# A change to a kernel

A Trainium2 kernel in raw Bass. Each change is traced through the code before it is run; then its result is given, and at the end why.

## The inputs

From the reference program:

~~~python
kernel_name = 'mk_xattn_ffn_d1_seqx_r4_42dba7'
~~~

The reference program's inputs, by name, type and shape:

~~~text
x: float32 [4, 512, 512]
ctx_2048: float32 [4, 512, 512]
L0_xattn_q_w: float32 [512, 2048]
L0_xattn_q_b: float32 [2048]
L0_xattn_k_w: float32 [512, 2048]
L0_xattn_k_b: float32 [2048]
L0_xattn_v_w: float32 [512, 2048]
L0_xattn_v_b: float32 [2048]
L0_xattn_ki_w: float32 [512, 2048]
L0_xattn_ki_b: float32 [2048]
L0_xattn_vi_w: float32 [512, 2048]
L0_xattn_vi_b: float32 [2048]
L0_xattn_o_w: float32 [2048, 512]
L0_xattn_o_b: float32 [512]
L0_xattn_nq_s: float32 [2048]
L0_xattn_nkt_s: float32 [2048]
L0_xattn_nki_s: float32 [2048]
L0_ffn_w1: float32 [1408, 512]
L0_ffn_w2: float32 [512, 1408]
L0_ffn_w3: float32 [1408, 512]
~~~

## The kernel

This version passes the check below. Parts that the changes do not touch are left out, as marked.

~~~python
from contextlib import ExitStack
import concourse.bass as bass
from concourse import mybir
ALU = mybir.AluOpType
ACT = mybir.ActivationFunctionType
F32 = mybir.dt.float32
F16 = mybir.dt.float16
BF16 = mybir.dt.bfloat16
U32 = mybir.dt.uint32
AX = mybir.AxisListType
RMAX = bass.bass_isa.ReduceOp.max
RADD = bass.bass_isa.ReduceOp.add
P = 128
NB, S, D = 4, 512, 512
H, DH = 16, 128
INNER = H * DH
N_IMG = 257
NT = S // P
# ... lines 19 to 25 left out
NU = H * NT
EPS_RMS, EPS_LN, EPS_Q = 1e-6, 1e-5, 1e-5
SX = 1024.0
SP_ = 4096.0
# ... lines 30 to 35 left out
GROUPS = ((0, N_IMG), (N_IMG, S))
def build(nc, x, ctx_in, q_w, q_b, k_w, k_b, v_w, v_b, ki_w, ki_b, vi_w, vi_b, o_w, o_b,
          nq_s, nkt_s, nki_s, w1, w2, w3, out):
    ctx = ExitStack()
    with ctx:
        def sb(name, shape, dt):
            return ctx.enter_context(nc.sbuf_tensor(name, shape, dt))
# ... lines 43 to 50 left out
        qt = sb("qt", [P, 2, H, S], F16)
        kt = sb("kt", [P, 2, H, S], F16)
        vt = sb("vt", [P, 2, NT, INNER], F16)
        ws = sb("ws", [P, 4, 2, NK, 512], F16)
        xc = sb("xc", [P, 2, 2, NK, S], F16)
        xt = xc[:, 0]
        ct = xc[:, 1]
        buf = sb("buf", [P, 8, 512], F32)
        bufa = buf[:, 0:4, :]
        bufb = buf[:, 4:8, :]
        pt = sb("pt", [P, 2, 2 * NT, S], F16)
        wide = sb("wide", [P, 4, 512], F32)
        p16 = wide[:, :, :].bitcast(F16)
        rtmp = wide[:, 1:4, :]
        cl_rows = wide[0:NB, 0, :]
        xres = sb("xres", [P, NT, D], F32)
        acc_q = sb("acc_q", [P, 512], F32)
        vrow = acc_q[0:NB, :]
        acc_k = sb("acc_k", [P, 512], F32)
        rob = sb("rob", [P, 2, 512], F32)
        rkb = rob[:, 0, :]
        obb = rob[:, 1, :]
        junk = rob[:, :, :].bitcast(BF16)
        ob_row = sb("ob_row", [1, 512], F32)
        ident = sb("ident", [P, P], F32)
        ones = sb("ones", [P, P], F32)
        identb = sb("identb", [P, P], BF16)
        unmagic = sb("unmagic", [P, 1], F32)
        magic = sb("magic", [P, 1], F32)
        par_rows = buf[:, 7, 0:P]
        par = sb("par", [P, 8, H], F32)
        bvo = sb("bvo", [P, H], F32)
        clf = sb("clf", [P, NK * NB], F32)
        clt = sb("clt", [P, 2, NK * NB], F16)
        csc = sb("csc", [P, 2], F32)
        csv = sb("csv", [P, NC], F32)
        stat = sb("stat", [P, 28], F32)
        astat = sb("astat", [P, 28], F32)
        fb = sb("fb", [P, 28], F32)
        uw = sb("uw", [P, 28], F32)
        sw = sb("sw", [P, 28], F32)
        wmx = sb("wmx", [P, 4], F32)
        mx = sb("mx", [P, 24], F32)
        amx = sb("amx", [P, 24], F32)
        msc = sb("msc", [P, 3], F32)
        isc = sb("isc", [P, 3], F32)
        pfn = sb("pfn", [P, 3], F32)
        sc = sb("sc", [P, 24], F32)
        gsc = sb("gsc", [P, 5], F32)
        nuw = sb("nuw", [P, 3, H], F32)
        nb = sb("nb", [P, 3, H], F32)
        sqs = sb("sqs", [P, 3, NC], F32)
        svs = sb("svs", [P, NC, 2], F32)
        sos = sb("sos", [P, 2, 2], F32)
        avec = sb("avec", [P, 3, H], F32)
        bvec = sb("bvec", [P, 3, H], F32)
        bvs = sb("bvs", [P, 2, H], F16)
        bsc = sb("bsc", [P, 2], F32)
        bso = sb("bso", [P, 2, 2], F32)
        lnst = sb("lnst", [P, NT, 6], F32)
        lnag = sb("lnag", [P, NT, 2], F32)
        lnr = sb("lnr", [P, 4, NT], F32)
        rest = sb("rest", [P, NT, 6], F32)
        lnm = sb("lnm", [P, TILES, 2], F32)
        lnf = sb("lnf", [P, 5, TILES], F32)
        rq = sb("rq", [P, 4, NT], F32)
        fmx = sb("fmx", [P, 6], F32)
        ffac = sb("ffac", [P, 3, TILES], F32)
        fhs = sb("fhs", [P, 2], F32)
        smax = sb("smax", [P, 8, 2], F32)
# ... lines 121 to 126 stand in the diff
        vt_flat = vt[:, :, :, :].rearrange("p a t n -> p (a t n)")
        vt_raw = vt_flat.bitcast(F32)
        pt_flat = pt[:, :, :, :].rearrange("p a t s -> p (a t s)")
        UNIT = [halves(vt_raw[:, j * 2048:(j + 1) * 2048]) for j in range(4)]
        UNIT.append(halves(xres[:, :, :].rearrange("p t n -> p (t n)")))
        UNIT.append(halves(wide[:, :, :].rearrange("p t n -> p (t n)")))
        def head_unit(buf_, c):
            return buf_[:, :, c * HC:(c + 1) * HC, :].bitcast(F32).rearrange("p a h s -> p a (h s)")
        c_rows = [vt_raw[:, 0:2048].rearrange("p (t n) -> p t n", t=NT),
                  vt_raw[:, 6144:8192].rearrange("p (t n) -> p t n", t=NT)]
        def c_raw(b):
            return c_rows[min(b, 1)]
        x_kt = head_unit(kt, 0).rearrange("p a (t n) -> p a t n", t=2)
        def x_tile(b, t):
            return x_kt[:, t // 2, t % 2, :] if b else c_rows[1][:, t, :]
        def x_loaded(b):
            return 16 + 32 * b
        f_raw = vt_raw[:, 0:NK * F]
        f_tern = pt_flat.bitcast(BF16)[:, 0:NK * F]
        f_turned = vt_flat.bitcast(BF16)[:, 0:NK * F]
        fw = kt[:, :, :, :].rearrange("p a h s -> p (a h s)").bitcast(BF16)
        xall = vt_raw.rearrange("p (t n) -> p t n", t=TILES)
        qf = qt[:, :, :, :].rearrange("p a h s -> p (a h s)")
        fo = [0]
        def carve(cols, dt):
            n = cols * (2 if dt == F32 else 1)
            v = qf[:, fo[0]:fo[0] + n].bitcast(dt)
            fo[0] += n
            return v
        x_first = xc[:, 0].rearrange("p a k n -> p (a k n)").bitcast(F32).rearrange("p (t n) -> p t n", t=NT)
        w1t = fw[:, 0:NK * F]
        w2t = ws[:, :, :, :, :].rearrange("p s a k n -> p (s a k n)").bitcast(BF16)[:, 0:NK * F]
        w3t = fw[:, NK * F:2 * NK * F]
        f_x = buf[:, 0, :]
        f_xr = buf[:, 1, :]
        f_xq = buf[:, 2, 0:256].bitcast(BF16)
        f_xqt = buf[:, 2, 256:512].bitcast(BF16)
        f_sg = carve(F, F32)
        f_h = carve(F, F32)
        f_h2 = carve(F, F32)
        f_hq = carve(F, BF16)
        f_hqt = carve(F, BF16)
        f_y = carve(512, F32)
        f_d = wide[:, 0, :]
        psum = pb("psum", [P, 8, 512])
        bank = [psum[:, i, :] for i in range(8)]
        c_bank = [bank[5], bank[6], bank[7], bank[4]]
        def x_bank(b, k):
            return bank[k % 3] if b else c_bank[k]
        s_const = sem("constants_made")
        s_identb = sem("bf16_identity_made")
        s_rawl = [sem(f"raw_chunk_loaded_in_unit{i}") for i in range(6)]
        s_qraw = [sem(f"q_w_chunk{c}_loaded") for c in range(NC)]
        s_kraw = [sem(f"k_w_chunk{c}_loaded") for c in range(NC)]
        s_par = sem("parameter_rows_loaded")
        s_clr = sem("last_image_keys_loaded")
        s_part = sem("parameters_transposed")
        s_parc = sem("parameters_kept")
        s_pmx = sem("parameter_maxima_made")
        s_pamx = sem("parameter_maxima_reduced")
        s_clm = sem("last_image_keys_maximum_made")
        s_obl = sem("o_bias_loaded")
        s_obm = sem("o_bias_multiplied")
        s_obr = sem("o_bias_row_summed")
# ... lines 191 to 238 left out
        s_exp = sem("exponentials_made")
        s_rec = sem("sums_inverted")
        s_srp = sem("inverted_sums_scaled")
        s_phi = sem("probabilities_of_image_high_made")
        s_pht = sem("probabilities_of_text_high_made")
# ... lines 244 to 356 left out
        LAG_MAX, LAG_REC, LAG_LOW = 1, 2, 4
# ... lines 358 to 413 left out
        def _(sp):
# ... lines 415 to 533 left out
                sp.wait_ge(s_ssq, 2 * b + 1)
                load_row(b, 0)
                sp.wait_ge(s_qk, 32 * b + 32)
                load(WV, 1)
                load(WVI, 1)
            def load_row(b, c):
                if b == 1 and c == 0:
                    sp.wait_ge(s_vls, 16 * NC)
                sp.wait_ge(s_rlo, 4 * b + c)
                sp.dma_start(vrow[0:1, :], v_last[b:b + 1, c * 512:(c + 1) * 512]).then_inc(s_vll, 16)
            def store_rows(c):
                sp.wait_ge(s_vle, c + 1)
                sp.dma_start(v_last[:, c * 512:(c + 1) * 512], vrow).then_inc(s_vls, 16)
            def row(b, c):
                if b == 0:
                    store_rows(c)
                elif c:
                    load_row(b, c)
            def core(b):
                for u in range(NU):
                    n = NU * b + u
                    if u == 0:
                        row(b, 0)
                    if u == 1:
                        row(b, 1)
                    if u == 7:
                        row(b, 2)
                    if u == 15:
                        row(b, 3)
                    if u == 36 and b < NB - 1:
                        sp.wait_ge(s_smm, NU * b + 16)
                        load_x_raw(b + 1)
                    h, i = u // NT, u % NT
                    if i == 0:
                        wait(sp, s_pv, H * b + h - 1)
                    sp.wait_ge(s_plo, n + 1)
                    sp.dma_start_transpose(pt[:, h % 2, :, i * P:(i + 1) * P], p16[:, n % 4, :])\
                      .then_inc(s_pt[n % 8], 16)
            for b in range(NB):
                if b == 0:
                    first_head()
                else:
                    head(b)
                core(b)
            xall_b = xall.rearrange("p (b t) n -> p b t n", b=NB)
            x_mid_b = x_mid.rearrange("b p t n -> p b t n")
            sp.dma_start(x_first, x_mid_b[:, 0]).then_inc(s_xfirst, 16)
            sp.wait_ge(s_raw, NB * NU)
            sp.dma_start(w1t, ffn_t[0, :, :]).then_inc(s_fw[0], 16)
            sp.dma_start(w3t, ffn_t[1, :, :]).then_inc(s_fw[1], 16)
            sp.wait_ge(s_op, 16 * NB - 8)
            sp.dma_start(w2t, ffn_t[2, :, :]).then_inc(s_fw[2], 16)
            sp.wait_ge(s_pv, NB * H)
            sp.dma_start(xall_b[:, 0], x_mid_b[:, 0]).then_inc(s_xall[0], 16)
            sp.dma_start(xall_b[:, 1:NB - 1], x_mid_b[:, 1:NB - 1]).then_inc(s_xall[1], 16)
            sp.wait_ge(s_lnm, 8 * NB)
            sp.dma_start(xall_b[:, NB - 1], xres[:, :, :]).then_inc(s_xall[2], 16)
            with sp.Fori(0, TILES) as t:
                rwait(sp, s_fy, t + 1 + CR1)
                sp.dma_start(out_view[bass.ds(t, 1)].rearrange("t p n -> (t p) n"), f_y).then_inc(s_fout, 16)
            sp.wait_ge(s_fout, 16 * TILES + 1)
        @block.gpsimd
        def _(pool):
            pool.memset(ident[:, :], 0.0).then_inc(s_const, 1)
# ... lines 598 to 603 stand in the diff
            pool.wait_ge(s_const, 3)
            pool.tensor_copy(identb[:, :], ident[:, :]).then_inc(s_identb, 1)
            for s, n in ((s_fout, CR1), (s_fxr, CR1), (s_fxq, CR1), (s_fy, CR1)):
                pool.sem_inc(s, n)
            def context_max(b):
                pool.wait_ge(s_cmx, b + 1)
                pool.partition_all_reduce(amx[:, 17:18], mx[:, 17:18], P, RMAX).then_inc(s_camx, 1)
            def statistics(c0, c1, op):
                pool.partition_all_reduce(astat[:, c0:c1], stat[:, c0:c1], P, op).then_inc(s_arq, 1)
            def qk_high(b, ph, j):
                n = 32 * b + 16 * ph + j
                pool.wait_ge(s_qkt, n + 1)
                if ph and j % 2:
                    pool.wait_ge(s_ktc, 8 * b + j // 2 + 1)
                pool.tensor_copy((qt, kt)[ph][:, 0, j, :], bufa[:, j % 4, :]).then_inc(s_qkh, 1)
            def add_bias(b):
                pool.wait_ge(s_xres, 16 * b + 16)
                for t in range(NT):
                    pool.tensor_tensor(xres[:, t, :], xres[:, t, :], obb, ALU.add).then_inc(s_xob, 1)
            def head(b):
                for j in range(H):
                    qk_high(b, 0, j)
                    if j == 2:
                        context_max(b)
                    if j == 5 and b:
                        pool.wait_ge(s_fsum, b)
                        pool.partition_all_reduce(amx[:, b - 1:b], mx[:, b - 1:b], P, RADD).then_inc(s_famx, 1)
                    if b == 0 and j == 7:
                        pool.wait_ge(s_dst, 4)
                        statistics(4, 8, RMAX)
                    if b == 0 and j == 11:
                        pool.wait_ge(s_dst, 8)
                        statistics(8, 12, RMAX)
                if b == 0:
                    pool.wait_ge(s_ast, 6)
                    statistics(20, 22, RADD)
                for j in range(H):
                    qk_high(b, 1, j)
                    if b == 0 and j == 7:
                        pool.wait_ge(s_ast, 8)
                        statistics(24, 26, RADD)
                    if b == 0 and j == 11:
                        pool.wait_ge(s_ast, 12)
                        statistics(12, 16, RADD)
                if b == 0:
                    pool.wait_ge(s_ast, 16)
                    statistics(16, 20, RADD)
                else:
                    add_bias(b)
            def core(b):
                for s in range(NU + LAG_REC):
                    u = s - LAG_MAX
                    if 0 <= u < NU:
                        n = NU * b + u
                        pool.wait_ge(s_raw, n + 1)
                        pool.tensor_scalar(snmax[:, n % 8, :], smax[:, n % 8, :], -1.0, None, ALU.mult)\
                            .then_inc(s_rdy, 1)
# ... lines 661 to 673 stand in the diff
                    add_bias(0)
            pool.wait_ge(s_ast, 4)
            statistics(0, 4, RADD)
            pool.wait_ge(s_pmx, 1)
            pool.partition_all_reduce(amx[:, 9:17], mx[:, 9:17], P, RMAX).then_inc(s_pamx, 1)
            pool.wait_ge(s_clm, 1)
            pool.partition_all_reduce(amx[:, 23:24], mx[:, 23:24], P, RMAX).then_inc(s_pamx, 1)
            for b in range(NB):
                head(b)
                core(b)
            def x_quant(t):
                rwait(pool, s_fa, (t + 1) * FA_PER)
                rwait(pool, s_fxq, t + CR1)
                pool.tensor_scalar(f_xr, f_x, fhs[:, 0:1], MAGIC, ALU.mult, ALU.add).then_inc(s_fxr, 1)
                rwait(pool, s_fxr, t * 2 + 1 + CR1)
                pool.tensor_scalar(f_xr, f_xr, MAGIC + 127.0, MAGIC - 128.0, ALU.min, ALU.max).then_inc(s_fxr, 1)
                rwait(pool, s_fxr, t * 2 + 2 + CR1)
                rwait(pool, s_fxe, t + CR1)
                pool.tensor_scalar(f_xq, f_xr, MAGIC, None, ALU.subtract).then_inc(s_fxq, 1)
            def final(t):
                rwait(pool, s_fyr, t + 1 + CR1)
                rwait(pool, s_fout, 16 * t + CR1)
                pool.tensor_tensor(f_y, f_d, xrow(t), ALU.add).then_inc(s_fy, 1)
            def body(t):
                if inside(t - 3):
                    final(t - 3)
                if inside(t + 2):
                    x_quant(t + 2)
            x_quant(0)
            x_quant(1)
            ffn_tiles(pool, body)
        @block.scalar
        def _(act):
            for s, n in ((s_fxe, CR1), (s_he, CR1), (s_hq, CR1), (s_fyr, CR1)):
                act.sem_inc(s, n)
            for v in range(8):
                act.dma_start(par_rows[v * H:(v + 1) * H, :],
# ... lines 711 to 717 stand in the diff
                col = STAT_COL[w, c]
                act.wait_ge(loaded, value)
                wait(act, s_ast, n_ast[0])
                act.activation(halves(junk.rearrange("p a n -> p (a n)")), chunk, ACT.Square, scale=2.0 ** -20,
                               accum_out=stat[:, col:col + 1]).then_inc(s_ast, 1)
                n_ast[0] += 1
            def split_high(n):
                w, c, t = SPLITS[n]
                chunk, loaded, value = source(w, c)
                act.wait_ge(loaded, value)
                act.wait_ge(s_sw, SW_OF[w, c])
                before = [e[2] for e in SPLITS[:n]].count(t)
                if before:
                    act.wait_ge(s_wst[t], 16 * before)
                if n in SPLIT_FREE:
                    act.wait_ge(s_qk, SPLIT_FREE[n])
                col = STAT_COL[w, c]
                act.activation(split_target(n, 0), chunk, ACT.Identity, scale=sw[:, col:col + 1]).then_inc(s_whi, 1)
            def x_high(b):
                for k in range(NK):
                    act.wait_ge(s_itr, b * 8 + k + 1)
                    act.activation(xt[:, 0, k, :], x_bank(b, k), ACT.Identity, scale=SX).then_inc(s_ihi, 1)
            def context_high(b):
                act.wait_ge(s_ccs, b + 1)
                for k in range(NK):
                    act.wait_ge(s_itr, b * 8 + 4 + k + 1)
                    act.activation(ct[:, 0, k, :], c_bank[k], ACT.Identity, scale=sc[:, 0:1]).then_inc(s_ihi, 1)
            def layernorm_root(b):
                act.wait_ge(s_lvar, b + 1)
                act.activation(lnr[:, 0, :], lnag[:, :, 1], ACT.Sqrt).then_inc(s_sql, 1)
            def q_tile(b, j):
                n, i, c = 32 * b + j, j % 4, j // HC
                act.wait_ge(s_qk, n + 1)
                wait(act, s_qkl, n - 3)
                act.activation(bufa[:, i, :], bank[i], ACT.Identity, scale=avec[:, 0, j:j + 1],
                               bias=bvec[:, 0, j:j + 1]).then_inc(s_qkt, 1)
                wait(act, s_acc, n - 3)
                act.activation(bufb[:, i, :], bank[i], ACT.Square, scale=sqs[:, 0, c:c + 1],
                               bias=par[:, V_QB, j:j + 1]).then_inc(s_qks, 1)
            def k_tile(b, j):
                n, i, c = 32 * b + 16 + j, j % 4, j // HC
                act.wait_ge(s_qk, n + 1)
                act.wait_ge(s_qkl, n - 3)
                if j % 2:
                    act.wait_ge(s_ktc, 8 * b + j // 2 + 1)
                    act.activation(bufa[:, i, 0:N_IMG], bank[i][:, 0:N_IMG], ACT.Identity,
                                   scale=avec[:, 2, j:j + 1], bias=bvec[:, 2, j:j + 1]).then_inc(s_qkt, 1)
                else:
                    act.activation(bufa[:, i, 0:N_IMG], bank[i][:, 0:N_IMG], ACT.Identity,
                                   scale=avec[:, 2, j:j + 1], bias=bvec[:, 2, j:j + 1])
                    act.activation(bufa[:, i, N_IMG:S], bank[i][:, N_IMG:S], ACT.Identity,
                                   scale=avec[:, 1, j:j + 1], bias=bvec[:, 1, j:j + 1]).then_inc(s_qkt, 1)
                act.wait_ge(s_acc, n - 3)
                act.activation(bufb[:, i, 0:N_IMG], bank[i][:, 0:N_IMG], ACT.Square,
                               scale=sqs[:, 2, c:c + 1], bias=par[:, V_KIB, j:j + 1])
                act.activation(bufb[:, i, N_IMG:S], bank[i][:, N_IMG:S], ACT.Square,
                               scale=sqs[:, 1, c:c + 1], bias=par[:, V_KB, j:j + 1]).then_inc(s_qks, 1)
            def head(b):
                if b == 0:
                    split_high(0)
                    split_high(1)
                    act.wait_ge(s_scq, 1)
                else:
                    act.wait_ge(s_plo, NU * b)
# ... lines 782 to 874 left out
            def core(b):
# ... lines 876 to 884 left out
                for s in range(N_SLOTS):
                    u = s - LAG_MAX
                    if 0 <= u < NU:
                        n = NU * b + u
                        act.wait_ge(s_rdy, n + 1)
                        for k, (c0, c1) in enumerate(GROUPS):
                            e = act.activation(buf[:, n % 8, c0:c1], buf[:, n % 8, c0:c1], ACT.Exp,
                                               bias=snmax[:, n % 8, k:k + 1], accum_out=ssum[:, n % 8, k:k + 1])
                        e.then_inc(s_exp, 1)
                    weights(b, s)
                    u = s - LAG_REC
                    if 0 <= u < NU:
                        n = NU * b + u
                        act.wait_ge(s_srp, n + 1)
                        if n >= 4:
                            act.wait_ge(s_pt[(n - 4) % 8], 16 * ((n - 4) // 8 + 1))
                        act.activation(p16[:, n % 4, 0:N_IMG], buf[:, n % 8, 0:N_IMG], ACT.Copy,
                                       scale=srp[:, n % 8, 0:1]).then_inc(s_phi, 1)
# ... lines 903 to 924 left out
            def ffn_start():
# ... lines 926 to 928 left out
                act.wait_ge(s_plo, NB * NU)
# ... lines 930 to 992 left out
        def _(dve):
# ... lines 994 to 1001 left out
            def layernorm_statistics(b):
# ... lines 1003 to 1009 left out
                dve.tensor_scalar(lnag[:, :, 1], lnag[:, :, 1], EPS_LN, None, ALU.add).then_inc(s_lvar, 1)
            def layernorm(b):
                dve.wait_ge(s_sql, b + 1)
                step(dve.reciprocal(lnr[:, 1, :], lnr[:, 0, :]))
                step(dve.tensor_tensor(lnr[:, 2, :], lnr[:, 1, :], lnr[:, 1, :], ALU.mult))
                step(dve.tensor_tensor(lnr[:, 2, :], lnr[:, 2, :], lnag[:, :, 1], ALU.mult))
                step(dve.tensor_scalar(lnr[:, 2, :], lnr[:, 2, :], -0.5, 1.5, ALU.mult, ALU.add))
# ... lines 1017 to 1029 left out
            def context_scale(b):
# ... lines 1031 to 1035 left out
                dve.reciprocal(sc[:, 0:1], sc[:, 9:10]).then_inc(s_ccs, 1)
# ... lines 1037 to 1049 left out
            def weight_scales(k, c0, c1, squares):
# ... lines 1051 to 1060 left out
                dve.reciprocal(sw[:, c0:c1], u).then_inc(s_sw, 1)
# ... lines 1062 to 1070 left out
            def q_scales():
# ... lines 1072 to 1075 left out
                step(dve.tensor_scalar(sc[:, 12:13], wmx[:, 0:1], ROOT_D, B(V_QB), ALU.mult, ALU.add))
# ... lines 1077 to 1079 left out
                step(dve.reciprocal(gsc[:, 0:1], sc[:, 12:13]))
# ... lines 1081 to 1099 left out
            def k_scales(b):
# ... lines 1101 to 1103 left out
                step(dve.tensor_scalar(sc[:, 13:14], wmx[:, 1:2], sc[:, 19:20], B(V_KB), ALU.mult, ALU.add))
                step(dve.tensor_scalar(sc[:, 14:15], wmx[:, 2:3], sc[:, 19:20], B(V_KIB), ALU.mult, ALU.add))
# ... lines 1106 to 1109 left out
                step(dve.reciprocal(gsc[:, 1:3], sc[:, 13:15]))
# ... lines 1111 to 1116 left out
            def v_scales(b):
                step(dve.tensor_scalar(sc[:, 15:16], wmx[:, 3:4], amx[:, 18:19], ROOT_D, ALU.mult, ALU.mult))
                step(dve.tensor_scalar(sc[:, 20:21], sc[:, 15:16], 2.0, B(V_VB), ALU.mult, ALU.add))
                step(dve.tensor_scalar(sc[:, 16:17], sc[:, 20:21], B(V_VIB), None, ALU.add))
# ... lines 1121 to 1123 left out
                step(dve.reciprocal(gsc[:, 3:5], sc[:, 15:17]))
                for t in range(2):
                    step(dve.tensor_scalar(svs[:, :, t], uwg[:, :, t], gsc[:, 3:4], sc[:, 9:10], ALU.mult, ALU.mult))
                step(dve.tensor_scalar(sc[:, 7:8], sc[:, 15:16], gsc[:, 4:5], 1.0 / SP_, ALU.mult, ALU.mult))
                dve.tensor_scalar(sos[:, :, :], uwg[:, 0:2, 2:4], sc[:, 16:17], None, ALU.mult).then_inc(s_scv, 1)
                dve.wait_ge(s_scv, b + 1)
            def v_constants():
                step(dve.tensor_reduce(wmx[:, 3:4], fbg[:, :, 0:2], AX.XY, ALU.max))
                step(dve.tensor_scalar(bsc[:, 0:1], amx[:, 12:13], amx[:, 13:14], TINY, ALU.add, ALU.max))
# ... lines 1133 to 1135 left out
                step(dve.reciprocal(bsc[:, 1:2], bsc[:, 0:1]))
# ... lines 1137 to 1145 left out
                step(dve.reciprocal(csc[:, 1:2], csc[:, 0:1]))
# ... lines 1147 to 1158 left out
            def ternary_scale(b):
# ... lines 1160 to 1162 left out
                dve.reciprocal(isc[:, w:w + 1], msc[:, w:w + 1]).then_inc(s_fsc, 1)
            def ternary(b):
                dve.wait_ge(s_frnd, b)
                dve.tensor_scalar(f_tern, f_raw, -MAGIC, 1.0, ALU.add, ALU.min).then_inc(s_tern, 1)
                dve.wait_ge(s_tern, 2 * b - 1)
                dve.tensor_scalar(f_tern, f_tern, -1.0, None, ALU.max).then_inc(s_tern, 1)
            def qk_low(b, ph, j):
# ... lines 1170 to 1175 left out
                dve.tensor_tensor(acc[:, :], acc[:, :], bufb[:, i, :], ALU.add).then_inc(s_acc, 1)
            def text_keys(b, j):
# ... lines 1178 to 1180 left out
                dve.tensor_scalar(bufa[:, i, N_IMG:S], bank[i][:, N_IMG:S], avec[:, 1, j:j + 1], bvec[:, 1, j:j + 1],
                                  ALU.mult, ALU.add).then_inc(s_ktc, 1)
            def q_norm_sum(b):
                dve.wait_ge(s_ssq, 2 * b + 1)
                dve.tensor_scalar(rq[:, 0, :], bank[4][:, 0:NT], 1.0 / INNER, EPS_RMS, ALU.mult, ALU.add)\
                   .then_inc(s_ssr, 1)
            def q_norm(b):
                dve.wait_ge(s_sqn, 2 * b + 1)
                step(dve.reciprocal(rq[:, 2, :], rq[:, 1, :]))
                step(dve.tensor_tensor(rq[:, 3, :], rq[:, 2, :], rq[:, 2, :], ALU.mult))
                step(dve.tensor_tensor(rq[:, 3, :], rq[:, 3, :], rq[:, 0, :], ALU.mult))
                step(dve.tensor_scalar(rq[:, 3, :], rq[:, 3, :], -0.5, 1.5, ALU.mult, ALU.add))
                step(dve.tensor_tensor(rq[:, 2, :], rq[:, 3, :], rq[:, 2, :], ALU.mult))
                step(dve.tensor_scalar(rq[:, 2, :], rq[:, 2, :], sc[:, 12:13], float(DH) ** -0.5, ALU.mult, ALU.mult))
            def k_norm(b):
                dve.wait_ge(s_ssq, 2 * b + 2)
                dve.tensor_scalar(rtmp[:, 0, :], bank[4], 1.0 / INNER, EPS_RMS, ALU.mult, ALU.add).then_inc(s_ssr, 1)
                dve.wait_ge(s_sqn, 2 * b + 2)
                step(dve.reciprocal(rkb, rtmp[:, 1, :]))
                step(dve.tensor_tensor(rtmp[:, 2, :], rkb, rkb, ALU.mult))
                step(dve.tensor_tensor(rtmp[:, 2, :], rtmp[:, 2, :], rtmp[:, 0, :], ALU.mult))
                step(dve.tensor_scalar(rtmp[:, 2, :], rtmp[:, 2, :], -0.5, 1.5, ALU.mult, ALU.add))
# ... lines 1203 to 1263 left out
                            v_constants()
                            v_scales(0)
                        for n in AFTER_K[c]:
                            split_low(n)
                k_norm(b)
            def v_low(b, c, i):
                n = 16 * b + 4 * c + i
                dve.wait_ge(s_vhi, n + 1)
                cs = svs[:, c, 0:1] if i in (2, 3) else svs[:, c, 1:2]
                high, low = (vt[:, a, i, c * 512:(c + 1) * 512] for a in range(2))
                dve.scalar_tensor_tensor(out=low, in0=job_bank(b, ("v", c, i)), scalar=cs, in1=high, op0=ALU.mult,
                                         op1=ALU.subtract).then_inc(s_vlo, 1)
            def row_low(b, c):
                dve.wait_ge(s_rhi, 4 * b + c + 1)
                dve.wait_ge(s_vlo, 16 * b + 4 * c + 3)
                high, low = (vt[0:1, a, 2, c * 512:(c + 1) * 512] for a in range(2))
                dve.scalar_tensor_tensor(out=low, in0=vrow[0:1, :], scalar=gsc[0:1, 3:4], in1=high, op0=ALU.mult,
                                         op1=ALU.subtract).then_inc(s_rlo, 1)
            def bias_row(b, g):
                dve.wait_ge(s_obl, 16)
                dve.wait_ge(s_obm, g + 1)
                wait(dve, s_obr, g)
                dve.scalar_tensor_tensor(out=ob_row[0:1, :], in0=job_bank(b, ("r", g, 0))[0:1, :],
                                         scalar=bso[0:1, g // 2, g % 2:g % 2 + 1], in1=ob_row[0:1, :], op0=ALU.mult,
                                         op1=ALU.add).then_inc(s_obr, 1)
            def bias_spread(b):
                dve.wait_ge(s_obm, NC + 1)
                dve.tensor_copy(obb, job_bank(b, ("s", 0, 0))).then_inc(s_obb, 1)
            def output_part(b, g, i):
                n = 16 * b + 4 * g + i
                dve.wait_ge(s_op, n + 1)
                if b == 0 and g < NC - 1:
                    dve.wait_ge(s_xres, 16)
                else:
                    dve.wait_ge(s_xob, 4 * b + 4)
                if g:
                    dve.wait_ge(s_res, n - 3)
                dve.scalar_tensor_tensor(out=xres[:, i, :], in0=job_bank(b, ("o", g, i)),
                                         scalar=sos[:, g // 2, g % 2:g % 2 + 1], in1=xres[:, i, :], op0=ALU.mult,
                                         op1=ALU.add).then_inc(s_res, 1)
            def job_read(b, job):
                for kind, g, _ in whole_before(b, job):
                    if kind == "r":
                        bias_row(b, g)
                    if kind == "s":
                        bias_spread(b)
                kind, c, i = job
                if kind == "v":
                    v_low(b, c, i)
                    if i == NT - 1:
                        row_low(b, c)
                else:
                    output_part(b, c, i)
            def core(b):
                for job in JOBS[1][:EARLY_JOBS]:
                    job_read(b, job)
                for s in range(N_SLOTS):
                    u = s - LAG_MAX
                    if 0 <= u < NU:
                        n = NU * b + u
                        dve.wait_ge(s_smm, n + 1)
                        wait(dve, s_plo, n - 7)
                        for k, (c0, c1) in enumerate(GROUPS):
                            ins = dve.tensor_tensor_reduce(out=buf[:, n % 8, c0:c1], in0=bank[n % 3][:, c0:c1],
                                                           in1=rkb[:, c0:c1], scale=rq[:, 2, u % NT:u % NT + 1],
                                                           scalar=-3.0e38, op0=ALU.mult, op1=ALU.max,
                                                           accum_out=smax[:, n % 8, k:k + 1])
                        ins.then_inc(s_raw, 1)
# ... lines 1332 to 1339 stand in the diff
                        dve.wait_ge(s_phi, n + 1)
                        dve.wait_ge(s_pht, n + 1)
                        for k, (c0, c1) in enumerate(GROUPS):
                            ins = dve.scalar_tensor_tensor(out=p16[:, n % 4, S + c0:S + c1], in0=buf[:, n % 8, c0:c1],
                                                           scalar=srp[:, n % 8, k:k + 1], in1=p16[:, n % 4, c0:c1],
                                                           op0=ALU.mult, op1=ALU.subtract)
                        ins.then_inc(s_plo, 1)
                    for job in ended_in(s - 1):
                        job_read(b, job)
                    if s >= LAG_OLOW and (s - LAG_OLOW) % NT == 0:
                        h = (s - LAG_OLOW) // NT
                        if h < H:
                            dve.wait_ge(s_ohi, H * b + h + 1)
                            dve.scalar_tensor_tensor(out=qt[:, 1, h, :], in0=bank[3 + h % 2], scalar=sc[:, 7:8],
                                                     in1=qt[:, 0, h, :], op0=ALU.mult, op1=ALU.subtract)\
                               .then_inc(s_olo, 1)
                    if b < NB - 1 and s == STATS_SLOT:
                        layernorm_statistics(b + 1)
                        dve.wait_ge(s_rlo, 4 * b + 4)
                        step(dve.memset(acc_q[:, :], 0.0))
                    if b < NB - 1 and s == XN_SLOT:
                        layernorm(b + 1)
                    if b == NB - 1 and s == FFN_SLOT + 1:
                        ffn_start()
                for i in range(NT):
                    job_read(b, ("o", NC - 1, i))
                    if b < NB - 1 and i == 1:
                        x_low(b + 1, (0, 1, 2))
                    if b < NB - 1 and i == 2:
                        x_low(b + 1, (3,))
            nf = [0]
            def lf(ins):
                nf[0] += 1
                ins.then_inc(s_lnf, 1)
                dve.wait_ge(s_lnf, nf[0])
            def layernorm_factors(part):
                f = [lnf[:, k, LN_PARTS[part]] for k in range(5)]
                mean, var = lnm[:, LN_PARTS[part], 0], lnm[:, LN_PARTS[part], 1]
                dve.wait_ge(s_lnm, 8 * (NB - 1 + part))
                lf(dve.tensor_scalar(f[0], var, EPS_LN, None, ALU.add))
                dve.wait_ge(s_fsq, 1 + part)
                lf(dve.reciprocal(f[2], f[1]))
                lf(dve.tensor_tensor(f[3], f[2], f[2], ALU.mult))
                lf(dve.tensor_tensor(f[3], f[3], f[0], ALU.mult))
                lf(dve.tensor_scalar(f[3], f[3], -0.5, 1.5, ALU.mult, ALU.add))
                lf(dve.tensor_tensor(f[1], f[3], f[2], ALU.mult))
                lf(dve.scalar_tensor_tensor(out=f[4], in0=mean, scalar=-1.0, in1=f[1], op0=ALU.mult, op1=ALU.mult))
                assert nf[0] == LNF_STEPS * (part + 1)
            def ffn_start():
                layernorm_factors(0)
                for t in range(2):
                    x_max(t)
                    x_step(t)
                    x_scales(t)
            def x_max(t):
                rwait(dve, s_fxn, t + 1)
                dve.tensor_reduce(fmx[:, 0:1], f_x, AX.X, ALU.max, apply_absolute_value=True).then_inc(s_fa, 1)
            def x_step(t):
                rwait(dve, s_fa, t * FA_PER + 1)
                dve.tensor_scalar(fmx[:, 1:2], fmx[:, 0:1], EPS_Q, 1.0 / 127.0, ALU.max, ALU.mult).then_inc(s_fa, 1)
            def x_scales(t):
                rwait(dve, s_fa, t * FA_PER + 2)
                dve.reciprocal(fhs[:, 0:1], fmx[:, 1:2]).then_inc(s_fa, 1)
                dve.tensor_scalar(ffac[:, 0:2, bass.ds(t, 1)].rearrange("p a b -> p (a b)"), msc[:, 0:2], fmx[:, 1:2],
                                  None, ALU.mult).then_inc(s_fa, 1)
# ... lines 1405 to 1407 left out
                rwait(dve, s_hr, 2 * t + CR1)
                dve.scalar_tensor_tensor(out=f_h[:, c0:c0 + n], in0=bank[2 + 2 * (f % 2)][:, 0:n],
                                         scalar=ffac[:, 1, bass.ds(t, 1)], in1=f_sg[:, c0:c0 + n],
                                         op0=ALU.mult, op1=ALU.mult).then_inc(s_h, 1)
            def hidden_max(t, f):
                c0, n = FCH[f]
                rwait(dve, s_h, t * 3 + f + 1 + CR3)
                dve.tensor_reduce(fmx[:, 2 + f:3 + f], f_h[:, c0:c0 + n], AX.X, ALU.max,
                                  apply_absolute_value=True).then_inc(s_fc, 1)
            def h_scale(t):
                m = [3]
                def go(ins, hold=True):
                    m[0] += 1
                    ins.then_inc(s_fc, 1)
                    if hold:
                        rwait(dve, s_fc, t * FC_PER + m[0])
                rwait(dve, s_fc, t * FC_PER + 3)
                go(dve.tensor_scalar(fmx[:, 5:6], fmx[:, 2:3], fmx[:, 3:4], fmx[:, 4:5], ALU.max, ALU.max))
                go(dve.tensor_scalar(fmx[:, 5:6], fmx[:, 5:6], EPS_Q, 1.0 / 127.0, ALU.max, ALU.mult))
                go(dve.tensor_scalar(ffac[:, 2, bass.ds(t, 1)], msc[:, 2:3], fmx[:, 5:6], None, ALU.mult), False)
                go(dve.reciprocal(fhs[:, 1:2], fmx[:, 5:6]))
                assert m[0] == FC_PER, m[0]
                rwait(dve, s_hq, t + CR1)
                dve.tensor_scalar(f_h2, f_h, fhs[:, 1:2], MAGIC, ALU.mult, ALU.add).then_inc(s_hr, 1)
                rwait(dve, s_hr, 2 * t + 1 + CR1)
                dve.tensor_scalar(f_h2, f_h2, MAGIC + 127.0, MAGIC - 128.0, ALU.min, ALU.max).then_inc(s_hr, 1)
            dve.wait_ge(s_part, 1)
            step(dve.tensor_copy(par[:, :, :], bank[0][:, 0:P].rearrange("p (v h) -> p v h", v=8)))
            dve.tensor_copy(clf[:, :], bank[1][:, 0:NK * NB]).then_inc(s_parc, 1)
            dve.wait_ge(s_parc, 1)
            dve.tensor_reduce(mx[:, 23:24], clf[:, :], AX.X, ALU.max, apply_absolute_value=True).then_inc(s_clm, 1)
            dve.tensor_reduce(mx[:, 9:17], par[:, :, :], AX.X, ALU.max, apply_absolute_value=True).then_inc(s_pmx, 1)
            step(dve.tensor_tensor(bvo[:, :], par[:, V_VB, :], par[:, V_VIB, :], ALU.add))
            step(dve.memset(acc_q[:, :], 0.0))
            step(dve.memset(acc_k[:, :], 0.0))
            layernorm_statistics(0)
            layernorm(0)
            weight_scales(1, 0, 4, True)
            q_scales()
            x_low(0)
            for b in range(NB):
                head(b)
                core(b)
            def body(t):
                if inside(t):
                    hidden(t, 0)
                if inside(t + 2):
                    x_max(t + 2)
                if inside(t):
                    hidden_max(t, 0)
                if inside(t + 2):
                    x_step(t + 2)
                if inside(t):
                    hidden(t, 1)
                if inside(t + 2):
                    x_scales(t + 2)
                if inside(t):
                    hidden_max(t, 1)
                    hidden(t, 2)
                    hidden_max(t, 2)
                    h_scale(t)
                if t_is(t, 0):
                    residual_statistics(NB - 1)
                    layernorm_factors(1)
            ffn_tiles(dve, body)
# ... lines 1473 to 1479 stand in the diff
                pe.transpose(bank[1][:, k * NB:(k + 1) * NB], cl_rows[:, k * P:(k + 1) * P], ident[0:NB, 0:NB])
            pe.transpose(bank[0][:, 0:P], par_rows, ident[:, :]).then_inc(s_part, 1)
            def triple(dst, lh, ll, rh, rl, first, last):
                pe.matmul(dst, lh, rh, start=first, stop=False)
                pe.matmul(dst, lh, rl, start=False, stop=False)
                return pe.matmul(dst, ll, rh, start=False, stop=last)
            def project(dst, lhs, rhs, ks=range(NK)):
                for k in ks:
                    mm = triple(dst, lhs(0, k), lhs(1, k), rhs(0, k), rhs(1, k), k == 0, k == NK - 1)
                return mm
            def transpose_x(b, ks=range(NK)):
                pe.wait_ge(s_xn, 4 * b + 4)
                for k in ks:
                    if b and k == 3:
                        pe.wait_ge(s_ilo, 8 * b + 1)
                    for t in range(NT):
                        mm = pe.transpose(x_bank(b, k)[:, t * P:(t + 1) * P], x_tile(b, t)[:, k * P:(k + 1) * P],
                                          ident[:, :])
                    mm.then_inc(s_itr, 1)
            def transpose_context(b):
                pe.wait_ge(s_cin, 16 * b + 16)
                pe.wait_ge(s_ilo, 8 * b + 4)
                wait(pe, s_res, 16 * b)
                for k in range(NK):
                    for t in range(NT):
                        mm = pe.transpose(c_bank[k][:, t * P:(t + 1) * P], c_raw(b)[:, t, k * P:(k + 1) * P],
                                          ident[:, :])
                    mm.then_inc(s_itr, 1)
            def head(b):
                pe.wait_ge(s_ilo, 8 * b + 4)
                if b == 0:
                    pe.wait_ge(s_parc, 1)
                wait(pe, s_raw, NU * b)
                wait(pe, s_olo, H * b)
                for j in range(H):
                    c, i = j // HC, j % HC
                    w = weight_ready(pe, b, WQ, c)
                    wait(pe, s_qks, 32 * b + j - 3)
                    project(bank[i], lambda a, k: w[:, a, k, i * P:(i + 1) * P], lambda a, k: xt[:, a, k, :])\
                        .then_inc(s_qk, 1)
                    if j == 9:
                        transpose_context(b)
                pe.wait_ge(s_ilo, 8 * b + 8)
                for j in range(H):
                    c, i = j // HC, j % HC
                    w = weight_ready(pe, b, WK, c)
                    wi = weight_ready(pe, b, WKI, c)
                    pe.wait_ge(s_qks, 32 * b + 16 + j - 3)
                    if j >= 4 and j % 2:
                        pe.wait_ge(s_ktc, 8 * b + (j - 4) // 2 + 1)
                    project(bank[i][:, 0:N_IMG], lambda a, k: wi[:, a, k, i * P:(i + 1) * P],
                            lambda a, k: ct[:, a, k, 0:N_IMG])
                    project(bank[i][:, N_IMG:S], lambda a, k: w[:, a, k, i * P:(i + 1) * P],
                            lambda a, k: ct[:, a, k, N_IMG:S]).then_inc(s_qk, 1)
                    if j == 5:
                        pe.wait_ge(s_acc, 32 * b + 16)
                        for t in range(NT):
                            mm = pe.matmul(bank[4][:, t:t + 1], acc_q[:, t * P:(t + 1) * P], ones[:, 0:1],
                                           start=True, stop=True)
                        mm.then_inc(s_ssq, 1)
            def k_norm_sum(b):
                pe.wait_ge(s_acc, 32 * b + 32)
                pe.wait_ge(s_ssr, 2 * b + 1)
                pe.matmul(bank[4], ones[:, :], acc_k[:, :], start=True, stop=True).then_inc(s_ssq, 1)
# ... lines 1544 to 1608 left out
            def core(b):
# ... lines 1610 to 1614 left out
                for s in range(N_SLOTS):
                    if s < NU:
                        n, h, i = NU * b + s, s // NT, s % NT
# ... lines 1618 to 1624 left out
                    if s >= LAG_PV and (s - LAG_PV) % NT < 2 and (s - LAG_PV) // NT < H:
                        h, part = (s - LAG_PV) // NT, (s - LAG_PV) % NT
                        if part == 0:
                            for i in range(NT):
                                n = NU * b + h * NT + i
# ... lines 1630 to 1644 left out
                for i in range(NT):
                    half_job(b, ("o", NC - 1, i), 0)
                    half_job(b, ("o", NC - 1, i), 1)
                    if b < NB - 1 and i == 1:
                        wait(pe, s_raw, NU * (b + 1))
# ... lines 1650 to 1705 left out
_OUTS = [((NB, S, D), 'float32')]
# ... lines 1707 to 1723 left out
~~~

## The check

Each version is built for the chip and then run in the instruction-level simulator with its race detector on. The run must end, and the outputs must be finite and agree with the reference within bounds. A version can fail by a data race, a semaphore race, a deadlock, NaN or inf, wrong values, a read of memory that it has not written, or a refusal by the build. The simulator fills memory that was never written with NaN and refuses most reads of bytes that still belong to an earlier tile. The race detector takes semaphore waits and drains, with what follows from them, as order. Queue order serves between TensorE's matmuls and transposes, except in the row-tile case below; on another engine it does not order a compute instruction's write after an earlier compute instruction's read, whatever the distance. It also counts as data races, when nothing orders them, two engines on one PSUM bank and 32-partition quadrant, reads included; two matmuls from different row tiles of one tiling mode into one bank and quadrant; and two Pool instructions in which different Q7 cores both read or both write the same 16 partitions, the cores being counted from each operand's start partition. A wait on an engine's compute instruction covers its earlier compute instructions. Most reads of SBUF or PSUM bytes last written under another tensor's name are refused, padding included.

## Change 1, to the kernel above

~~~diff
--- before.py
+++ after.py
@@ -121,6 +121,7 @@
         snmax = sb("snmax", [P, 8, 2], F32)
         ssum = sb("ssum", [P, 8, 2], F32)
         srec = sb("srec", [P, 8, 2], F32)
+        spc = sb("spc", [P, 2], F32)
         srp = sb("srp", [P, 8, 2], F32)
         def halves(ap):
             return ap.rearrange("p (a n) -> p a n", a=2)
@@ -598,6 +599,7 @@
             pool.memset(ones[:, :], 1.0).then_inc(s_const, 1)
             pool.memset(unmagic[:, :], -MAGIC).then_inc(s_identb, 1)
             pool.memset(magic[:, :], MAGIC).then_inc(s_identb, 1)
+            pool.memset(spc[:, :], SP_).then_inc(s_identb, 1)
             pool.wait_ge(s_const, 2)
             pool.affine_select(out=ident[:, :], in_=ident[:, :], compare_op=ALU.not_equal, fill=1.0, base=0,
                                pattern=[[-1, P]], channel_multiplier=1).then_inc(s_const, 1)
@@ -661,13 +663,15 @@
                     u = s - LAG_REC
                     if 0 <= u < NU:
                         n = NU * b + u
-                        pool.wait_ge(s_rec, n + 1)
-                        pool.tensor_scalar(srp[:, n % 8, :], srec[:, n % 8, :], SP_, 0.0, ALU.mult, ALU.add)\
+                        pool.wait_ge(s_exp, n + 1)
+                        pool.wait_ge(s_identb, 4)
+                        pool.tensor_scalar(srp[:, n % 8, :], ssum[:, n % 8, :], -1.0, SP_, ALU.pow, ALU.mult)\
                             .then_inc(s_srp, 1)
+                        pool.wait_ge(s_srp, n + 1)
                         if n >= 4:
                             pool.wait_ge(s_pt[(n - 4) % 8], 16 * ((n - 4) // 8 + 1))
-                        pool.tensor_scalar(p16[:, n % 4, N_IMG:S], buf[:, n % 8, N_IMG:S], srec[:, n % 8, 1:2], SP_,
-                                           ALU.mult, ALU.mult).then_inc(s_pht, 1)
+                        pool.tensor_scalar(p16[:, n % 4, N_IMG:S], buf[:, n % 8, N_IMG:S], srp[:, n % 8, 1:2], None,
+                                           ALU.mult).then_inc(s_pht, 1)
                 if b == 0:
                     pool.wait_ge(s_obb, 1)
                     pool.wait_ge(s_res, 12)
@@ -711,7 +715,7 @@
                               par_dram[v].rearrange("(h d) -> h d", h=H)).then_inc(s_par, 16)
             act.dma_start(cl_rows, ctx_in[:, N_IMG - 1, :]).then_inc(s_clr, 16)
             act.dma_start(ob_row[0:1, :], o_b.rearrange("(a n) -> a n", a=1)).then_inc(s_obl, 16)
-            act.wait_ge(s_identb, 3)
+            act.wait_ge(s_identb, 4)
             n_ast = [0]
             def square_sum(w, c):
                 chunk, loaded, value = source(w, c)
@@ -1332,8 +1336,7 @@
                     u = s - LAG_REC
                     if 0 <= u < NU:
                         n = NU * b + u
-                        dve.wait_ge(s_exp, n + 1)
-                        dve.reciprocal(srec[:, n % 8, :], ssum[:, n % 8, :]).then_inc(s_rec, 1)
+                        pass
                     u = s - LAG_LOW
                     if 0 <= u < NU:
                         n = NU * b + u
@@ -1473,7 +1476,7 @@
         @block.tensor
         def _(pe):
             pe.wait_ge(s_const, 3)
-            pe.wait_ge(s_identb, 3)
+            pe.wait_ge(s_identb, 4)
             pe.wait_ge(s_par, 16 * 8)
             pe.wait_ge(s_clr, 16)
             for k in range(NK):
~~~

### Trace

1. The diff, hunk by hunk.
 - Allocation: new SBUF tensor `spc`, [P, 2] F32.
 - Pool start: `memset(spc, SP_)` adds one increment to `s_identb`.
 - Pool core: `s_rec` wait becomes `s_exp`; a wait `s_identb >= 4` is added. `srp` now comes from `ssum` by pow and mult. A self-wait on `s_srp` is added. The text half of `p16` is scaled by `srp[..., 1:2]`.
 - Scalar start: `s_identb` wait goes from 3 to 4.
 - Vector core: the `s_exp` wait and the reciprocal into `srec` are removed.
 - Tensor start: `s_identb` wait goes from 3 to 4.

2. Space. Large tensors in bytes per partition: qt, kt, vt, ws 4 x 32768 = 131072; xc, buf, pt 49152; wide, xres 16384; acc_q, acc_k, rob, ob_row 10240; ident, ones, identb 1280. That is 208128. With NK = 4 and TILES = 16 (16 token tiles), the printed small tensors add 3952 unpadded, giving 212080. The Trainium skill gives about 208 KiB usable, 212992. The 8 new bytes make 212088. If each tensor were rounded to 32 bytes, about 368 bytes of rounding plus 32 for `spc` would still give 212480. Lines 43 to 50 are left out, so the total is not fully closed, but the printed part fits.

3. Count on `s_identb`. Increments are `unmagic`, `magic`, `spc`, then `identb` copy: 4, all on Pool. Both printed foreign waits ask for 4, so every increment is needed and no subset can satisfy them. The Pool core wait for 4 is met by its own earlier instructions, so it cannot block. Is `spc` read before being written? No printed line reads it at all; it is a leftover operand.

4. Are the new operands legal? `pool.tensor_scalar(srp[...], ssum[...], -1.0, SP_, ALU.pow, ALU.mult)` has an SBUF source and destination, fp32, with two immediates. No PSUM is touched, so Pool's lack of a PSUM port does not matter. The Trainium skill does not say whether pow is available on this engine. The second call, `srp[:, n % 8, 1:2], None, ALU.mult`, is a per-partition scalar with one op.

5. Values. Each group's `Exp` uses the negated group maximum as bias, so each sum is about 1 or larger: 257 and 255 columns. Then x ** -1 lies between roughly 1/257 and 1. No zero or negative base occurs, so pow gives no NaN. Times 4096 is an exact power-of-two scale, hence `buf * (r * 4096)` equals the former `(buf * r) * 4096`. For the image group Scalar multiplies by `srp[..., 0:1]` as before. The low half subtracts with the same `srp`. Only the rounding of the reciprocal can differ.

6. Read after write of `ssum` by Pool. For n = 0, Pool at slot 2 waits `s_exp >= 1`. The increment sits on the second `Exp` and covers the first. Both accumulator columns and both halves of `buf[:, 0]` are written. At n = 100 the slot is 4 and the wait is 101; at n = 255 the slot is 7 and the wait is 256. These match one increment per unit.

7. Write after read of `ssum`. Does `Exp` for n = 8 overwrite slot 0 while Pool reads it for n = 0? Scalar waits `s_rdy >= 9`. Pool issues `snmax` for 8 at its slot 9, after `srp` for 0 at slot 2, and a wait on an engine's compute instruction covers its earlier compute instructions. Scalar's own `act.wait_ge(s_srp, n + 1)` for n = 0 also covers it.

8. Write after read of `srp`. The old `s_rec` wait ordered Pool behind Vector's low part of n - 8. Is that order lost? For n = 8, Pool waits `s_exp >= 9`; that `Exp` waited `s_rdy >= 9`, which follows Pool's `s_raw >= 9`. Vector's raw for 8 followed `wait(dve, s_plo, n - 7)`, that is `s_plo >= 1`: low for 0 is complete. That low waited `s_phi >= 1` and `s_pht >= 1`, so the Scalar and Pool readers are done too.

9. Read after write inside Pool: `srp` feeds the next instruction as a pointer scalar. `pool.wait_ge(s_srp, n + 1)` stands between them and counts exactly the one increment of this unit.

10. `p16` reuse. At n = 4, `s_pt[0] >= 16` shows transpose 0 read both halves of slot 0. At n = 12, `s_pt[0] >= 32` is required. Transpose 0 waited `s_plo >= 1`, so Vector's read of the high half and write of the low half are finished. For n = 0 to 3 at b = 0 there is no such wait, while `p16` shares `wide` with `rtmp` in `k_norm`. Vector runs `k_norm` before core; Pool reached `s_exp` only through `s_raw >= n + 1`, which covers all of `k_norm`. The Scalar accesses to `wide` precede the observed `Exp`.

11. What did Vector lose with its `s_exp` wait? Low part n reads `buf` written by `Exp`; `s_phi >= n + 1` is a later Scalar instruction and covers it. It reads `srp`; `s_pht >= n + 1` is a later Pool instruction. Vector's raw n rewrites `smax[:, n % 8]`, read by Pool's `snmax` for n - 8. The `s_plo >= n - 7` wait reaches `s_pht >= n - 7`, after that read. It also rewrites `buf[:, n % 8]`, whose Scalar and Pool readers come through the same chain. The low write into `p16[:, n % 4, S:]` is ordered after the old transpose through the `s_pt` waits before `s_phi` and `s_pht`. The `snmax` slot is safe: before `snmax` n, Pool has already waited for the `Exp` of n - 8.

12. A cycle? In slot 2, Pool does `snmax` for 1 before waiting on `s_exp >= 1`. Scalar does `Exp` 0 in slot 1 and `Exp` 1 in slot 2, then waits for `s_srp >= 1`. Pool supplies `s_rdy >= 2` first, then `s_srp`. Vector raw 8 needs low 0, issued at Vector slot 4, long before slot 9. The last units, 62 and 63 of an image, drain in Pool slots 64 and 65, since the loop is `NU + LAG_REC` = 66 long.

13. Leftovers. `s_rec` is never incremented and `srec` never written in the new version. The printed users, the Pool wait and the two Pool `tensor_scalar` reads, are all gone. Users in omitted lines cannot be checked. Head transitions do not need them: Scalar waits `s_plo >= NU * b`, which implies both high parts are done before `bufa` is reused.

14. Weighing. No certain fault appears in the printed lines. The riskiest new access is Pool's write to `srp[:, n % 8, :]` without the Vector reciprocal before it; `wait(dve, s_plo, n - 7)` ahead of raw n closes it. The remaining risk is pow being refused on Pool, then a hidden user of `s_rec` or `srec`. The forecast is that the version passes.

Verdict before the run: it passes the check (chance of passing: 82 in 100).

### Result

The version was refused by the build.

~~~text
AssertionError: tensor_scalar on nc.gpsimd: op0=pow and op1=mult must each be one of bypass, add, subtract, mult, max, min, is_equal, is_gt, is_ge, is_le, is_lt, the Pool engine's TENSOR_SCALAR op set (neuron-cc: NCC_IXCG966 "Instruction engine check failed (Pool)"; a bit-vector op pair is a Vector-engine-only form there, NCC_IBIR766). not_equal and the bit-vector ops run on nc.vector.tensor_scalar; divide, pow, mod and abs_max on neither engine's tensor_scalar
  line 1724, in kernel: build(nc, *args)
  line 596, in build: @block.gpsimd
  line 687, in _: core(b)
  line 668, in core: pool.tensor_scalar(srp[:, n % 8, :], ssum[:, n % 8, :], -1.0, SP_, ALU.pow, ALU.mult)\
~~~

## Trying a fix

The message refuses op0=pow, op1=mult in a `tensor_scalar` on `nc.gpsimd`. Line 668 is the new call that makes `srp` from `ssum` with `ALU.pow`; lines 687, 596 and 1724 only lead to it. mult is in the listed set, pow is not, and pow and divide are refused in `tensor_scalar` on both engines. Step 4 left this open. The other printed Pool `tensor_scalar` calls use mult, add, subtract, min and max only. A repair has to supply SP_ / sum on Pool without that form. `spc`, filled with `SP_` as [P, 2] and awaited by `s_identb >= 4`, is unread and has the shape of `ssum[:, n % 8, :]`, so it can be the numerator of a `tensor_tensor` divide. Giving the reciprocal back to Vector would undo the move.

~~~diff
--- before.py
+++ after.py
@@ -666,5 +666,5 @@
                         pool.wait_ge(s_exp, n + 1)
                         pool.wait_ge(s_identb, 4)
-                        pool.tensor_scalar(srp[:, n % 8, :], ssum[:, n % 8, :], -1.0, SP_, ALU.pow, ALU.mult)\
+                        pool.tensor_tensor(srp[:, n % 8, :], spc[:, :], ssum[:, n % 8, :], ALU.divide)\
                             .then_inc(s_srp, 1)
                         pool.wait_ge(s_srp, n + 1)
~~~

The refused form is gone, and 4096 / sum gives the same scale up to rounding, with sums of about 1 or more. The waits on `s_exp` and `s_identb` precede both reads, the increment of `s_srp` stays one per unit, and no space is added. The message speaks only of `tensor_scalar`, so divide in a Pool `tensor_tensor` is the main risk. A left-out user of `s_rec` or `srec` is the smaller one. A pass is likely. Chance of passing: 83 in 100.

The patched version was refused by the build.

~~~text
AssertionError: tensor_tensor on nc.gpsimd: divide with in0 dt.float32, in1 dt.float32 and out dt.float32 has no Pool-engine datapath: with a floating-point out the Pool engine runs only pow, or add, subtract and mult on floating-point inputs (neuron-cc: NCC_IBIR766 "the Pool engine only supports pow/add/subtract/mult for float TensorTensor", or NCC_IXCG966 / NCC_IXCG083 when in0 is a 32- or 64-bit integer); use nc.vector.tensor_tensor
  line 1724, in kernel: build(nc, *args)
  line 596, in build: @block.gpsimd
  line 687, in _: core(b)
  line 668, in core: pool.tensor_tensor(srp[:, n % 8, :], spc[:, :], ssum[:, n % 8, :], ALU.divide)\
~~~

### A second try, on top of the first

The first try was right about the pow in `tensor_scalar`, but its patch fell short. Line 668 now fails because divide in `tensor_tensor` on `nc.gpsimd`, with in0, in1 and out all dt.float32, has no Pool datapath. The message lists what Pool runs with a floating-point out: pow, add, subtract and mult. So Pool can raise the sums to -1 only with a tensor as exponent, and `tensor_tensor` leaves no second op for `SP_`. A repair has to supply two instructions, with a wait between them since the second reads the first's result. `spc` becomes the exponent -1.0, pow writes `srec` and increments `s_rec`, and after a wait the old `tensor_scalar` by `SP_` makes `srp`. nc.vector, which the message suggests, would undo the move.

~~~diff
--- before.py
+++ after.py
@@ -600,5 +600,5 @@
             pool.memset(unmagic[:, :], -MAGIC).then_inc(s_identb, 1)
             pool.memset(magic[:, :], MAGIC).then_inc(s_identb, 1)
-            pool.memset(spc[:, :], SP_).then_inc(s_identb, 1)
+            pool.memset(spc[:, :], -1.0).then_inc(s_identb, 1)
             pool.wait_ge(s_const, 2)
             pool.affine_select(out=ident[:, :], in_=ident[:, :], compare_op=ALU.not_equal, fill=1.0, base=0,
@@ -666,5 +666,7 @@
                         pool.wait_ge(s_exp, n + 1)
                         pool.wait_ge(s_identb, 4)
-                        pool.tensor_tensor(srp[:, n % 8, :], spc[:, :], ssum[:, n % 8, :], ALU.divide)\
+                        pool.tensor_tensor(srec[:, n % 8, :], ssum[:, n % 8, :], spc[:, :], ALU.pow).then_inc(s_rec, 1)
+                        pool.wait_ge(s_rec, n + 1)
+                        pool.tensor_scalar(srp[:, n % 8, :], srec[:, n % 8, :], SP_, 0.0, ALU.mult, ALU.add)\
                             .then_inc(s_srp, 1)
                         pool.wait_ge(s_srp, n + 1)
~~~

Both forms are now in the printed sets: pow on fp32 tensors, then mult and add. `s_rec` again rises once per unit, so its wait for n + 1 is exact, and no space is added. Pool rewrites slot n % 8 of `srec` only after its wait on `s_srp` for unit n - 8, which covers the old read. Sums of about 1 or more keep pow finite. The remaining risks are the accuracy of pow and a hidden race in left-out lines, both small. Chance of passing: 90 in 100.

The patched version passed the check.

The pass confirms that Pool accepts `ALU.pow` in `tensor_tensor`, and that the values and waits hold in the simulator; the patched version was not run on a chip. The patch cures the fault and keeps the inversion on Pool, at the cost of one more Pool instruction and one more self-wait per unit. The text half could instead read `srec` with `SP_` as second op, as before the change, without its wait on `s_srp`.

## Why change 1 failed

What decides the case is a rule of the build's own message: an op has to be in Pool's set for the instruction form that carries it, and the sets of `tensor_scalar` and `tensor_tensor` differ. Before the change Vector's `dve.reciprocal` made the inverse, and Pool only scaled it with `ALU.mult, ALU.add`. The edited call with `None, ALU.mult` was sound too: the patched version keeps it and passed.

On a chip. The build refuses this version, so no program exists and nothing reaches a chip.

The trace in hindsight. Step 4 went wrong. It quoted the deciding call, left open whether `pow` is available on Pool, and moved on. Step 5 then computed values as if `pow` existed there. Step 14 listed a refusal of `pow` only as a remaining risk and named the write to `srp` as the riskiest new access. The op and the instruction form were the real novelty.

The printed code gave a warning, though not the rule. Every printed `pool.tensor_scalar` before the change uses only `mult`, `add`, `subtract`, `min` or `max`, and every printed inversion is a `dve.reciprocal`. The change is the first printed use of `ALU.pow`, which made legality the first question.

The recounts in steps 3 and 12 hold: four increments on `s_identb` and 66 Pool slots. The version with change 1 alone never ran. The patched version kept its waits and ran without a reported race, which agrees with the ordering arguments.

To carry over. When a change moves work to another engine or puts a new ALU op into an instruction, check each op against that engine's set for that instruction form and its dtypes before tracing order or values. An op that Pool accepts in one form may be refused in another: `pow` on fp32 passed in `tensor_tensor` and was refused in `tensor_scalar`.
